# A change to a kernel

A Trainium2 kernel in raw Bass. Each change is traced through the code before it is run; then its result is given, and at the end why.

## The inputs

From the reference program:

~~~python
kernel_name = 'mk_rec_standalone_d1_rec_r8_67ad18'
~~~

The reference program's inputs, by name, type and shape:

~~~text
r_coords: float32 [2048, 10, 2]
r_region_idx: int32 [2048, 10]
r_poi_idx: int32 [2048, 10]
r_car_idx: int32 [2048]
r_week_idx: int32 [2048]
r_time_idx: int32 [2048]
L0_rec_region_tbl: float32 [1250, 8]
L0_rec_poi_tbl: float32 [64, 4]
L0_rec_car_tbl: float32 [62500, 16]
L0_rec_week_tbl: float32 [7, 3]
L0_rec_time_tbl: float32 [1440, 8]
L0_rec_W_rp: float32 [12, 32]
L0_rec_b_rp: float32 [32]
L0_rec_W_co: float32 [2, 8]
L0_rec_b_co: float32 [8]
L0_rec_conv_w: float32 [3, 40, 32]
L0_rec_conv_b: float32 [32]
L0_rec_Wih0: float32 [1024, 59]
L0_rec_Whh0: float32 [1024, 256]
L0_rec_bih0: float32 [1024]
L0_rec_bhh0: float32 [1024]
L0_rec_Wih1: float32 [1024, 256]
L0_rec_Whh1: float32 [1024, 256]
L0_rec_bih1: float32 [1024]
L0_rec_bhh1: float32 [1024]
L0_rec_W1: float32 [256, 512]
L0_rec_b1: float32 [512]
L0_rec_W2: float32 [512, 1024]
L0_rec_b2: float32 [1024]
L0_rec_W3: float32 [1024, 512]
L0_rec_b3: float32 [512]
~~~

## The kernel

This version passes the check below. Parts that the changes do not touch are left out, as marked.

~~~python
from contextlib import ExitStack
import concourse.bass as bass
from concourse import mybir
F32 = mybir.dt.float32
F32R = mybir.dt.float32r
F16 = mybir.dt.float16
BF16 = mybir.dt.bfloat16
I32 = mybir.dt.int32
ALU = mybir.AluOpType
ACT = mybir.ActivationFunctionType
AX = mybir.AxisListType
P = 128
NCOL = 512
GATE_I, GATE_F, GATE_G, GATE_O = range(4)
GATE_ORDER = (GATE_I, GATE_G, GATE_F, GATE_O)
HI, LO = 0, 1
DMA = 16
EXP_ONE = 1 << 23
EXP_MASK = 0x7F800000
EXP_LEAST = 121 * EXP_ONE
SCALE_FROM = (127 + 14 + 127) * EXP_ONE
UNSCALE_BY = 14 * EXP_ONE
PAIR = 2
PAIR_WIN = 4
HOT_STEPS = 6
class Cell:
    def __init__(self, layer, t, counts, bank0, before, slots=None, first=False, last=False, batch=None,
                 x_part=None):
        self.layer, self.t, self.first, self.last = layer, t, first, last
        self.batch, self.x_part = batch, x_part
        self.left = None
        self.leaves = False
        self.opening = False
        self.opens_f = layer == 0 and isinstance(t, int) and t == 1
        self.tile, self.half, self.rec, self.split = counts
        self.bank0 = bank0
        self.before = before
        self.read_slot, self.write_slot = slots if slots else ((t + 1) % 2, t % 2)
        self.gates = [g for g in GATE_ORDER if not (first and g == GATE_F)]
    def place(self, j, g):
        return j * len(self.gates) + self.gates.index(g)
    def bank(self, j, g):
        return (self.bank0 + self.place(j, g)) % 4
class Base:
    def __init__(self, n, steps, reg):
        self.batch = n
        tiles, halves = 8 * steps - 2, 2 * steps
        self.tiles, self.halves, self.recs = reg(n * tiles), reg(n * halves), reg(n * (halves - 2))
    def tile(self, t):
        return self.tiles + (8 * t - 2 if t else 0)
    def counts(self, layer, t):
        rec = self.recs + (2 * t - 2 if t else 0)
        return self.tile(t), self.halves + 2 * t, rec, (self.halves if layer == 0 else self.recs) + 2 * t
def plain(v):
    return v
def make_cell(base, layer, t, bank0, before, last_t):
    x_part = {(0, 0): 0, (0, 1): 1, (0, 2): 1}.get((layer, t))
    return Cell(layer, t, base.counts(layer, t), bank0, before, first=(t == 0), last=(layer == 1 and t == last_t),
                batch=base.batch, x_part=x_part)
def opening_cells(steps):
    base = Base(0, steps, plain)
    first = make_cell(base, 0, 0, 0, None, steps - 1)
    first.opening = True
    second = make_cell(base, 0, 1, 6 % 4, (0, base.tile(1)), steps - 1)
    second.x_part = None
    return first, second
def stages(eng, nbatch, steps):
    snap = eng.snap
    last_t = steps - 1
    tiles = 8 * steps - 2
    def cell(base, layer, t, bank0, before):
        return "cell", make_cell(base, layer, t, bank0, before, last_t)
    def body(n, following):
        reg = plain if isinstance(n, int) else snap
        base = Base(n, steps, reg)
        bank = 14 % 4
        yield cell(base, 1, 0, bank, (0, base.tile(2)))
        bank = (bank + 6) % 4
        yield cell(base, 0, 2, bank, (1, base.tile(1)))
        yield cell(base, 1, 1, bank, (0, base.tile(3)))
        yield cell(base, 0, 3, bank, (1, base.tile(2)))
        yield "turn", n, 1
        yield "conv", n, 1
        yield cell(base, 1, 2, bank, (0, base.tile(4)))
        with eng.Fori(0, steps - 6) as u:
            t = snap(u + 4)
            even, odd = snap(t % 2), snap((u + 1) % 2)
            tile, half = snap(base.tiles + u * 8 + 22), snap(base.halves + u * 2 + 6)
            rec = snap(base.recs + u * 2 + 4)
            yield "cell", Cell(0, t, (tile + 8, half + 2, rec + 2, half + 2), bank, (1, tile), slots=(odd, even),
                               batch=n, x_part=2)
            yield "cell", Cell(1, None, (tile, half, rec, rec + 2), bank, (0, tile + 16), slots=(even, odd))
        yield cell(base, 0, last_t - 1, bank, (1, base.tile(last_t - 2)))
        if following:
            yield "turn", n + 1, 0
            yield "turn_emb", n + 1
        yield cell(base, 1, last_t - 2, bank, (0, base.tile(last_t)))
        yield cell(base, 0, last_t, bank, (1, base.tile(last_t - 1)))
        if following:
            yield "conv", n + 1, 0
            yield "emb_gates", n + 1, 0
        upper = cell(base, 1, last_t - 1, bank, (0, base.tiles + tiles))
        upper[1].leaves = following
        yield upper
        before = (0, base.tiles + tiles)
        if following:
            yield "emb_gates", n + 1, 1
            after = Base(n + 1, steps, reg)
            opening = cell(after, 0, 0, bank, (1, base.tile(last_t)))
            opening[1].left = upper[1]
            yield opening
            bank = (bank + 6) % 4
            before = (0, after.tile(1))
            yield "emb_gates", n + 1, 2
            yield cell(base, 1, last_t, bank, before)
            yield cell(after, 0, 1, bank, (1, base.tiles + tiles))
        else:
            yield cell(base, 1, last_t, bank, (1, base.tile(last_t)))
        yield "head", n
    assert tiles * 2 % 4 == 0 and steps > 6
    with eng.Fori(0, nbatch - 1) as n:
        yield from body(n, True)
    yield from body(nbatch - 1, False)
def build(nc, d):
    B, T, _ = d["r_coords"].shape
    REG, D_REG = d["region_tbl"].shape
    POI, D_POI = d["poi_tbl"].shape
    CAR, D_CAR = d["car_tbl"].shape
    WEEK, D_WEEK = d["week_tbl"].shape
    TIME, D_TIME = d["time_tbl"].shape
    D_RP = d["W_rp"].shape[1]
    D_CO = d["W_co"].shape[1]
    TAPS, D_NV, D_CONV = d["conv_w"].shape
    D_FEAT = D_REG + D_POI + 2
    D_EMB = D_CAR + D_WEEK + D_TIME
    D_X = D_CONV + D_EMB
    GATES, H = d["Whh0"].shape
    HK = H // P
    M = GATES // P
    D1, D2, D3 = d["W1"].shape[1], d["W2"].shape[1], d["W3"].shape[1]
    K1, K2, O = D1 // P, D2 // P, D3 // P
    STEPS = T - TAPS + 1
    NB = B // NCOL
    GR = NCOL // P
    TT = P // D_CONV
    CH = STEPS // TT
    WIN = (TT + TAPS - 1)
    KF = WIN * D_FEAT
    KP = PAIR_WIN * D_FEAT
    Q = 32
    HALF = NCOL // 2
    assert HK == 2 and M == 8 and CH == 2 and D_RP + D_CO == D_NV and D_CONV == Q and D_EMB <= Q
    assert POI & (POI - 1) == 0 and TT == 2 * PAIR and PAIR_WIN == PAIR + TAPS - 1 and HOT_STEPS == WIN
    assert K1 == 4 and K2 == 8 and O == 4
    with ExitStack() as ctx:
        def sb(name, shape, dt, stack=ctx):
            return stack.enter_context(nc.sbuf_tensor(name, shape, dt))
        def sem(name):
            return ctx.enter_context(nc.semaphore(name))
# ... lines 160 to 165 left out
        feat = sb("feat", [P, GR, T, D_FEAT], F32)
        emb = sb("emb", [P, GR, 4, Q], F32)
        feat_t = sb("feat_t", [KF, CH, NCOL], F32)
        relu_part = sb("relu_part", [P, NCOL], F32)
# ... lines 170 to 195 left out
        with ExitStack() as early:
            poi_all = sb("poi_all", [POI, NCOL, T], I32, early)
            poi_hot = sb("poi_hot", [POI, NCOL, HOT_STEPS], BF16, early)
            PAD = (WIN - 1) * D_FEAT
# ... lines 200 to 207 left out
            poi_number = sb("poi_number", [POI, 1], F32, early)
        x_in = sb("x_in", [3 * Q, STEPS, NCOL], F32R)
        emb_gates = sb("emb_gates", [P, M, NCOL], F32)
        gates, cell_c, tanh_c, h_part = [], [], [], []
        def layer_buffers(layer):
            gates.append(sb(f"gates{layer}", [P, HK, 4, NCOL], F32))
            cell_c.append(sb(f"cell_c{layer}", [P, HK, NCOL], F32))
            tanh_c.append(sb(f"tanh_c{layer}", [P, HK, NCOL], F32))
            h_part.append(sb(f"h_part{layer}", [P, 2, 2, HK, NCOL], F16))
# ... lines 217 to 235 left out
        acc = ctx.enter_context(nc.psum_tensor("acc", [P, 4, NCOL], F32))
        aux = ctx.enter_context(nc.psum_tensor("aux", [P, 4, NCOL], F32))
# ... lines 238 to 244 left out
        w1_in, w2_in, b2_in, w3_in, b3_in = (sem("w1_in"), [sem("w2_in0"), sem("w2_in1")], sem("b2_in"), sem("w3_in"),
                                             sem("b3_in"))
        rows_first_in, rows_in = sem("rows_first_in"), [sem("rows0_in"), sem("rows1_in")]
        emb_rows_in = sem("emb_rows_in")
        zeroed, proj_zeroed = sem("zeroed"), sem("proj_zeroed")
        ident_zero, ident_ready = sem("ident_zero"), sem("ident_ready")
# ... lines 251 to 258 left out
        wx_acc, wx_hi_put, wx_lo_put = sem("wx_acc"), sem("wx_hi_put"), sem("wx_lo_put")
        emb_copied = sem("emb_copied")
        band_acc, band_put = sem("band_acc"), sem("band_put")
        w1_turned, w1_put = sem("w1_turned"), sem("w1_put")
# ... lines 263 to 274 left out
        def both(name):
            return [sem(f"{name}{layer}") for layer in range(2)]
        gate_acc, gate_act = both("gate_acc"), both("gate_act")
        gate_sum = sem("gate_sum")
        ig_done, fc_done, c_done, tanh_c_done = both("ig_done"), both("fc_done"), both("c_done"), both("tanh_c_done")
# ... lines 280 to 283 left out
        OPENING_TILES = 6
        OWN_STEPS = (WIN, T - WIN)
        tables = {"region": d["region_tbl"], "poi": d["poi_tbl"], "car": d["car_tbl"],
                  "week": d["week_tbl"], "time": d["time_tbl"]}
        EMB_PARTS = [[(j, g, i) for i, g in enumerate((GATE_I, GATE_G, GATE_O))] for j in range(HK)]
        EMB_PARTS.append([(j, GATE_F, 2 * j) for j in range(HK)])
        EMB_BEFORE = (0, 3, 6)
        QUARTERS = [(k, q) for k in range(HK) for q in range(2)]
        WH_BANKS = ((0, 1, 2, 3), (2, 0, 1, 3), (0, 1, 2, 3))
        acc_read = (gate_sum, gate_act[1])
        PAIR_DMAS = 3 * PAIR * 2
        def x_count(part, n):
            return ((n * 3 + PAIR_DMAS) * DMA, (n * 3 * (TT - 1) + PAIR_DMAS) * DMA, (n + 1) * (3 * TT * DMA))[part]
        def is_first(n):
            return isinstance(n, int) and n == 0
        def rows_count(n, c):
            if c == 0:
                return (n * (2 * GR * WIN) + GR * (WIN - PAIR_WIN)) * DMA
            return (n + 1) * (2 * GR * (T - WIN) * DMA)
        def chunk_of(n, c):
            return n * CH + c + 1
        block = ctx.enter_context(nc.Block())
        def put_x(eng, t, rows, chunk_cols, cols, put):
            for q, part in enumerate((conv_hi, conv_lo, conv_hi)):
                eng.dma_start(x_in[q * Q:(q + 1) * Q, t, cols].bitcast(F32),
                              part[rows, :, :].rearrange("p c n -> p (c n)")[:, chunk_cols].bitcast(F32)
                              ).then_inc(put, DMA)
        def put_pair(eng, s):
            for k in range(PAIR):
                for half in range(2):
                    row = (half * PAIR + k) * D_CONV
                    put_x(eng, s * PAIR + k, slice(row, row + D_CONV), slice(s * HALF, (s + 1) * HALF),
                          slice(half * HALF, (half + 1) * HALF), x_put[s])
        @block.sync
        def _(sp):
            def load(out, src, loaded):
                sp.dma_start(out, src, allow_slow_non_contiguous=True).then_inc(loaded, DMA)
            def load_rows(k):
                load(idx_raw[k][:, :, :].rearrange("p (n g) t -> p n g t", g=GR),
                     d[f"r_{k}_idx"].rearrange("(n p g) t -> p n g t", p=P, g=GR), idx_in[k])
            load_rows("region")
            for k in ("car", "week", "time"):
                load(idx_raw[k][:, :, 0].rearrange("p (n g) -> p n g", g=GR),
                     d[f"r_{k}_idx"].rearrange("(n p g) -> p n g", p=P, g=GR), idx_in[k])
            load(w1_nat[:, :, :], d["W1"].rearrange("(a p) n -> p a n", p=P), w1_in)
            load(w1_t[:, :, H], d["b1"].rearrange("(k p) -> p k", p=P), w1_in)
            w2_rows = d["W2"].rearrange("(k p) n -> p k n", p=P)
            load(w2[:, :, 0:D2 // 2], w2_rows[:, :, 0:D2 // 2], w2_in[0])
            load(w_nat[0][:, :, :], d["Whh0"].rearrange("(m p) k -> p m k", p=P), w_in[0])
            load(w2[:, :, D2 // 2:D2], w2_rows[:, :, D2 // 2:D2], w2_in[1])
            load(w3[:, :, :], d["W3"].rearrange("(k p) n -> p k n", p=P), w3_in)
            for i, k in ((1, "Wih1"), (2, "Whh1")):
                load(w_nat[i][:, :, :], d[k].rearrange("(m p) k -> p m k", p=P), w_in[i])
            load_rows("poi")
            for s in range(2):
                sp.wait_ge(conv_hi_put, s + 1)
                sp.wait_ge(conv_lo_put, s + 1)
                put_pair(sp, s)
            out_rows = d["out"].rearrange("(n p g) o -> p n g o", p=P, g=GR)
            for stage in stages(sp, NB, STEPS):
                kind = stage[0]
                if kind == "conv":
                    n, c = stage[1:]
                    sp.wait_ge(conv_hi_put, chunk_of(n, c) + 1)
                    sp.wait_ge(conv_lo_put, chunk_of(n, c) + 1)
                    for k in range(TT):
                        t = c * TT + k
                        put_x(sp, t, slice(k * D_CONV, (k + 1) * D_CONV), slice(c * NCOL, (c + 1) * NCOL),
                              slice(0, NCOL), x_put[0 if t == 0 else c + 1])
                elif kind == "head":
                    n = stage[1]
                    for g in range(GR):
                        sp.wait_ge(y_put, n * GR + g + 1)
                        sp.dma_start(out_rows[:, n, g, :], y[:, g, :]).then_inc(y_out, DMA)
                    sp.wait_ge(y_out, (n + 1) * GR * DMA)
                    sp.sem_inc(y_free, 1)
            sp.wait_ge(y_out, NB * GR * DMA)
        @block.gpsimd
        def _(pool):
            nc.gpsimd.memset(proj_t[:, :], 0.0).then_inc(proj_zeroed, 1)
            nc.gpsimd.memset(ident[:, :], 0.0).then_inc(ident_zero, 1)
            pool.wait_ge(ident_zero, 1)
            nc.gpsimd.affine_select(out=ident[:, :], in_=ident[:, :], compare_op=ALU.not_equal, fill=1.0,
                                    base=0, pattern=[[-1, P]], channel_multiplier=1).then_inc(ident_ready, 1)
            nc.gpsimd.iota(poi_number[:, :], pattern=[[0, 1]], base=0, channel_multiplier=1,
                           allow_small_or_imprecise_dtypes=True).then_inc(number_ready, 1)
            nc.gpsimd.memset(wx_rep[:, :, 3:7, D_EMB:Q], 0.0).then_inc(wx_copied, 1)
            nc.gpsimd.memset(emb[:, :, 0, D_EMB:Q], 0.0).then_inc(zeroed, 1)
            pool.wait_ge(zeroed, 1)
            for n in range(NB):
                def gather(k, out, g, t, landed):
                    pool.indirect_dma_start(out, None, tables[k],
                                            bass.IndirectOffsetOnAxis(ap=idx[k][:, n * GR + g, t:t + 1], axis=0)
                                            ).then_inc(landed, DMA)
                def gather_steps(begin, end, poi, landed):
                    for t in range(begin, end):
                        for g in range(GR):
                            gather("region", feat[:, g, t, 0:D_REG], g, t, landed)
                            if poi:
                                gather("poi", feat[:, g, t, D_REG:D_REG + D_POI], g, t, landed)
                def copy_coords():
                    nc.gpsimd.tensor_copy(feat[:, :, :, D_REG + D_POI:D_FEAT],
                                          coords[:, n * GR:(n + 1) * GR, :].rearrange("p g (t c) -> p g t c", c=2)
                                          ).then_inc(coords_put, 1)
                def gather_emb():
                    for g in range(GR):
                        gather("car", emb[:, g, 0, 0:D_CAR], g, 0, emb_rows_in)
                        gather("week", emb[:, g, 0, D_CAR:D_CAR + D_WEEK], g, 0, emb_rows_in)
                        gather("time", emb[:, g, 0, D_CAR + D_WEEK:D_EMB], g, 0, emb_rows_in)
                if n == 0:
                    pool.wait_ge(idx_ready, 1)
                    gather_steps(0, PAIR_WIN, False, rows_first_in)
                    pool.wait_ge(coords_in, DMA)
                    copy_coords()
                    pool.wait_ge(idx_ready, 4)
                    gather_emb()
                    gather_steps(PAIR_WIN, WIN, False, rows_in[0])
                    pool.wait_ge(idx_ready, 5)
                    gather_steps(WIN, T, True, rows_in[1])
                else:
                    for c in range(CH):
                        pool.wait_ge(turned[c], n)
                    copy_coords()
                    gather_steps(0, WIN, True, rows_in[0])
                    pool.wait_ge(emb_turned, n)
                    gather_emb()
                    gather_steps(WIN, T, True, rows_in[1])
                    pool.wait_ge(emb_rows_in, (n + 1) * (3 * GR * DMA))
                    nc.gpsimd.tensor_copy(emb[:, :, 1:4, :],
                                          emb[:, :, 0, :].unsqueeze(2).to_broadcast([P, GR, 3, Q])
                                          ).then_inc(emb_copied, 1)
        @block.scalar
        def _(act):
            def load(out, src, loaded):
                act.dma_start(out, src, allow_slow_non_contiguous=True).then_inc(loaded, DMA)
            nc.scalar.preload_act_table(ACT.Sigmoid)
            act.wait_ge(proj_zeroed, 1)
            load(proj_t[0:D_RP, PAD:PAD + D_REG + D_POI], d["W_rp"].rearrange("i o -> o i"), proj_in)
            load(proj_t[D_RP:D_NV, PAD + D_REG + D_POI:PAD + D_FEAT], d["W_co"].rearrange("i o -> o i"), proj_in)
            load(conv_w[:, :, :], d["conv_w"].rearrange("k i o -> i k o"), proj_in)
            load(proj_bias[0:D_RP, 0], d["b_rp"], proj_in)
            load(proj_bias[D_RP:D_NV, 0], d["b_co"], proj_in)
            for k in range(TT):
                load(conv_b[k * D_CONV:(k + 1) * D_CONV, 0], d["conv_b"], proj_in)
            load(poi_all[:, :, :].rearrange("k b t -> k (b t)"),
                 d["r_poi_idx"][0:NCOL, :].rearrange("(a b) t -> a (b t)", a=1).partition_broadcast(POI)[:, 0, :],
                 poi_all_in)
            load(poi_tbl[:, :], d["poi_tbl"], poi_tbl_in)
            load(wx_nat[:, :, 0:D_X], d["Wih0"].rearrange("(m p) k -> p m k", p=P), wx_in)
            load(coords[:, :, :].rearrange("p (n g) x -> p n g x", g=GR),
                 d["r_coords"].rearrange("(n p g) t c -> p n g (t c)", p=P, g=GR), coords_in)
            load(b2_col[:, :], d["b2"].rearrange("(k p) -> p k", p=P), b2_in)
            def put_w12(m):
                bank = acc[:, (m + 2) % 4, :]
                act.wait_ge(w12_acc, m + 1)
                nc.scalar.copy(w12_t[:, m, 0:H], bank[:, 0:H]).then_inc(w12_put, 1)
                nc.scalar.activation(w12_t[:, m, H:H + 1], bank[:, H:H + 1], ACT.Identity,
                                     bias=b2_col[:, m:m + 1]).then_inc(w12_put, 1)
            def put_wh_hi(i):
                for a, (k, q) in enumerate(QUARTERS):
                    act.wait_ge(wh_acc, 4 * i + a + 1)
                    nc.scalar.copy(wh[:, i, HI, k, q * NCOL:(q + 1) * NCOL], aux[:, WH_BANKS[i][a], :]
                                   ).then_inc(wh_hi_put, 1)
            def put_wx_hi():
                for b in range(4):
                    act.wait_ge(wx_acc, b + 1)
                    out, rows = (wx, 3 * Q) if b < 2 else (we, 4 * Q)
                    nc.scalar.copy(out[0:rows, b % 2 * NCOL:(b % 2 + 1) * NCOL], aux[0:rows, b, :]
                                   ).then_inc(wx_hi_put, 1)
            def put_head_t(o):
                act.wait_ge(head_t_acc, o + 1)
                nc.scalar.copy(head_t[:, o, :], acc[:, o, 0:H + 1]).then_inc(head_t_put, 1)
            def put_turned(out, source, ready, count, put):
                act.wait_ge(ready, count)
                nc.scalar.copy(out, source).then_inc(put, 1)
            def elu_parts(chunk, cols):
                act.wait_ge(conv_acc, chunk + 1)
                if is_first(chunk):
                    act.wait_ge(band_put, 3)
                else:
                    act.wait_ge(conv_lo_put, chunk)
                nc.scalar.activation(neg_part[:, cols], aux[:, 3, cols], ACT.Relu,
# ... lines 466 to 471 left out
            def emb_tanhs(n, source):
                act.wait_ge(emb_turned, n + 1)
                if not is_first(n):
                    act.wait_ge(emb_ready, n * 2)
                nc.scalar.activation(emb_tanh[:, :], source, ACT.Tanh).then_inc(emb_act, 1)
            def put_emb_gates(n, part):
                for i, (j, g, bank) in enumerate(EMB_PARTS[part]):
                    act.wait_ge(emb_gates_acc, n * M + EMB_BEFORE[part] + i + 1)
                    nc.scalar.copy(emb_gates[:, g * HK + j, :], aux[:, bank, :]).then_inc(emb_gates_put, 1)
            def cell_acts(s):
                layer = s.layer
                for j in range(HK):
                    if layer == 1:
                        act.wait_ge(h_done[1], ahead + s.half + j - 1)
                    for g in s.gates:
                        count = s.tile + s.place(j, g) + 1
                        if layer == 0 and not s.opening:
                            act.wait_ge(gate_sum, count)
                            source = gates[0][:, j, g, :]
                        else:
                            act.wait_ge(gate_acc[layer], count)
                            source = acc[:, s.bank(j, g), :]
                        m = g * HK + j
                        nc.scalar.activation(gates[layer][:, j, g, :], source,
                                             ACT.Tanh if g == GATE_G else ACT.Sigmoid,
                                             bias=gate_bias[:, layer, m:m + 1],
                                             scale=unscale[:, layer, m:m + 1]).then_inc(gate_act[layer], 1)
                    act.wait_ge(c_done[layer], s.half + j + 1)
                    nc.scalar.activation(tanh_c[layer][:, j, :], cell_c[layer][:, j, :], ACT.Tanh
                                         ).then_inc(tanh_c_done[layer], 1)
            act.wait_ge(wx_in, DMA)
            for k, first_col, copies, width in ((0, 0, 3, D_CONV), (3, D_CONV, 4, D_EMB)):
                nc.scalar.copy(wx_rep[:, :, k:k + copies, 0:width],
                               wx_nat[:, :, first_col:first_col + width].unsqueeze(2)
                               .to_broadcast([P, M, copies, width])).then_inc(wx_copied, 1)
            for b in range(2):
                act.wait_ge(w1_turned, b + 1)
# ... lines 509 to 513 left out
            load(b3_row[:, :], d["b3"].rearrange("(a n) -> a n", a=1).partition_broadcast(P)[:, 0, :], b3_in)
            act.wait_ge(b2_in, DMA)
            for m in range(4):
                put_w12(m)
# ... lines 518 to 533 left out
            act.wait_ge(bias_ready, 1)
            first, second = opening_cells(STEPS)
            cell_acts(first)
            for part in range(3):
# ... lines 538 to 541 left out
            cell_acts(second)
            for stage in stages(act, NB, STEPS):
                kind = stage[0]
                if kind == "turn":
# ... lines 546 to 556 left out
        def _(dve):
# ... lines 558 to 560 left out
            def indices(i, k, rows):
                dve.wait_ge(idx_in[k], DMA)
                raw = idx_raw[k]
                wrap = idx_wrap[:, :, 0:raw.shape[2]]
# ... lines 565 to 573 left out
            def row_scales(layer, matrices, steps):
                for i in matrices:
                    dve.wait_ge(w_in[i], DMA)
                    nc.vector.tensor_reduce(row_max[:, i, :], w_nat[i][:, :, :], AX.X, ALU.max,
                                            apply_absolute_value=True).then_inc(prep, 1)
                steps += len(matrices)
                dve.wait_ge(prep, steps)
                if len(matrices) == 2:
                    nc.vector.tensor_tensor(row_max[:, 1, :], row_max[:, 1, :], row_max[:, 2, :], ALU.max
                                            ).then_inc(prep, 1)
                    steps += 1
                    dve.wait_ge(prep, steps)
                bits = exp_bits[:, layer, :]
                nc.vector.tensor_scalar(bits, row_max[:, layer, :].bitcast(I32), EXP_MASK, None,
                                        ALU.bitwise_and).then_inc(prep, 1)
                dve.wait_ge(prep, steps + 1)
                nc.vector.tensor_scalar(bits, bits, float(EXP_LEAST), None, ALU.max).then_inc(prep, 1)
                dve.wait_ge(prep, steps + 2)
                nc.vector.tensor_scalar(row_scale[:, layer, :].bitcast(I32), bits, -1.0, float(SCALE_FROM),
                                        ALU.mult, ALU.add).then_inc(prep, 1)
                nc.vector.tensor_scalar(unscale[:, layer, :].bitcast(I32), bits, float(-UNSCALE_BY), None,
                                        ALU.add).then_inc(prep, 1)
                dve.wait_ge(prep, steps + 4)
                if layer == 0:
                    dve.wait_ge(ident_ready, 1)
                nc.vector.tensor_tensor(diag[layer][:, :, :], ident[:, :].unsqueeze(1).to_broadcast([P, M, P]),
                                        row_scale[:, layer, :].unsqueeze(2).to_broadcast([P, M, P]), ALU.mult
                                        ).then_inc(diag_ready, 1)
            def put_wh_lo(i):
                for a, (k, q) in enumerate(QUARTERS):
                    cols = slice(q * NCOL, (q + 1) * NCOL)
                    dve.wait_ge(wh_hi_put, 4 * i + a + 1)
                    nc.vector.tensor_tensor(wh[:, i, LO, k, cols], aux[:, WH_BANKS[i][a], :], wh[:, i, HI, k, cols],
                                            ALU.subtract).then_inc(wh_lo_put, 1)
            def put_wx_lo():
                for b in range(4):
                    out, rows = (wx, 3 * Q) if b < 2 else (we, 4 * Q)
                    cols = slice(b % 2 * NCOL, (b % 2 + 1) * NCOL)
                    dve.wait_ge(wx_hi_put, b + 1)
                    nc.vector.tensor_tensor(out[2 * Q:rows, cols], aux[2 * Q:rows, b, :],
                                            out[2 * Q:rows, cols].bitcast(F32), ALU.subtract).then_inc(wx_lo_put, 1)
            def put_band():
                dve.wait_ge(band_acc, 2)
                nc.vector.tensor_copy(conv_band[:, :], aux[0:KF, 0, 0:P]).then_inc(band_put, 1)
                nc.vector.tensor_tensor(conv_bias[:, :], aux[:, 1, 0:1], conv_b[:, :], ALU.add).then_inc(band_put, 1)
                dve.wait_ge(band_put, 2)
                nc.vector.tensor_scalar(conv_bias_neg[:, :], conv_bias[:, :], -1.0, None, ALU.mult
                                        ).then_inc(band_put, 1)
            def poi_one_hot():
                clamped = poi_all[:, :, 0:HOT_STEPS]
                dve.wait_ge(poi_all_in, DMA)
                nc.vector.tensor_scalar(clamped, clamped, float(-POI), float(POI - 1), ALU.max, ALU.min
                                        ).then_inc(poi_step, 1)
                dve.wait_ge(poi_step, 1)
                nc.vector.tensor_scalar(clamped, clamped, POI - 1, None, ALU.bitwise_and).then_inc(poi_step, 1)
                dve.wait_ge(poi_step, 2)
                dve.wait_ge(number_ready, 1)
                nc.vector.tensor_scalar(poi_hot[:, :, :], clamped, poi_number[:, 0:1], None, ALU.is_equal
                                        ).then_inc(poi_hot_ready, 1)
                dve.wait_ge(poi_tbl_in, DMA)
                rest = poi_tbl
                for k in range(3):
                    nc.vector.tensor_copy(poi_part[:, k, :], rest[:, :] if k == 0 else poi_rest[:, k - 1, :]
                                          ).then_inc(poi_hot_ready, 1)
                    if k < 2:
                        dve.wait_ge(poi_hot_ready, k + 2)
                        nc.vector.tensor_tensor(poi_rest[:, k, :], rest[:, :] if k == 0 else poi_rest[:, k - 1, :],
                                                poi_part[:, k, :], ALU.subtract).then_inc(poi_step, 1)
                        dve.wait_ge(poi_step, k + 3)
            def put_poi():
                dve.wait_ge(poi_acc, 1)
                part_rows = aux[:, 0, 0:GR * HOT_STEPS * 3 * D_POI].rearrange("p (r s) -> p r s", s=3 * D_POI)
                nc.vector.tensor_copy(poi_sum[:, :, :], part_rows[:, :, 2 * D_POI:3 * D_POI]).then_inc(poi_step, 1)
                dve.wait_ge(poi_step, 5)
                nc.vector.tensor_tensor(poi_sum[:, :, :], poi_sum[:, :, :], part_rows[:, :, D_POI:2 * D_POI],
                                        ALU.add).then_inc(poi_step, 1)
                dve.wait_ge(poi_step, 6)
                nc.vector.tensor_tensor(feat[:, :, 0:HOT_STEPS, D_REG:D_REG + D_POI],
                                        poi_sum[:, :, :].rearrange("p (g t) f -> p g t f", g=GR),
                                        part_rows[:, :, 0:D_POI].rearrange("p (g t) f -> p g t f", g=GR),
                                        ALU.add).then_inc(poi_put, 1)
# ... lines 655 to 675 left out
            def split_emb(n):
                dve.wait_ge(emb_act, n + 1)
                nc.vector.tensor_copy(emb_in[:, :], emb_tanh[:, :]).then_inc(emb_step, 1)
                dve.wait_ge(emb_step, n + 1)
                for q in (1, 3):
                    rows = slice(q * Q, (q + 1) * Q)
                    nc.vector.tensor_tensor(emb_in[rows, :], emb_tanh[rows, :], emb_in[rows, :].bitcast(F32),
                                            ALU.subtract).then_inc(emb_ready, 1)
            def add_embeddings(s, j, g):
                dve.wait_ge(gate_acc[0], s.tile + s.place(j, g) + 1)
                nc.vector.tensor_tensor(gates[0][:, j, g, :], acc[:, s.bank(j, g), :], emb_gates[:, g * HK + j, :],
                                        ALU.add).then_inc(gate_sum, 1)
            def sums(s, j):
                dve.wait_ge(emb_gates_put, s.batch * M + EMB_BEFORE[j + 1])
                for g in s.gates:
                    add_embeddings(s, j, g)
            def update_c(s, layer, j):
                tile = s.tile + j * len(s.gates)
                c = cell_c[layer][:, j, :]
                i_gate, f_gate, g_gate = (gates[layer][:, j, g, :] for g in (GATE_I, GATE_F, GATE_G))
                if layer == 0 and not s.first:
                    if s.opens_f:
                        dve.wait_ge(emb_gates_put, (s.batch + 1) * M)
                    for g in s.gates[0:-1]:
                        add_embeddings(s, j, g)
                dve.wait_ge(gate_act[layer], tile + 2)
                if s.first:
                    nc.vector.tensor_tensor(c, i_gate, g_gate, ALU.mult).then_inc(c_done[layer], 1)
                else:
                    nc.vector.tensor_tensor(ig[:, j, :], i_gate, g_gate, ALU.mult).then_inc(ig_done[layer], 1)
                if not s.first:
                    if layer == 0:
                        add_embeddings(s, j, GATE_O)
                    dve.wait_ge(gate_act[layer], tile + 3)
                    nc.vector.tensor_tensor(c, f_gate, c, ALU.mult).then_inc(fc_done[layer], 1)
                    dve.wait_ge(ig_done[layer], s.rec + (j + 1))
                    dve.wait_ge(fc_done[layer], s.rec + (j + 1))
                    nc.vector.tensor_tensor(c, c, ig[:, j, :], ALU.add).then_inc(c_done[layer], 1)
            def update_h(s, layer, j):
                split = s.split + j
                o_gate, th = gates[layer][:, j, GATE_O, :], tanh_c[layer][:, j, :]
                dve.wait_ge(gate_act[layer], s.tile + (j + 1) * len(s.gates))
                dve.wait_ge(tanh_c_done[layer], s.half + (j + 1))
                if s.last:
# ... lines 720 to 734 left out
            def cell(s):
                layer = s.layer
                if s.first and layer == 0:
                    if not s.opening:
                        sums(s, 0)
                    if s.left is not None:
                        update_h(s.left, 1, 1)
                    update_c(s, layer, 0)
                    if not s.opening:
                        sums(s, 1)
                    update_c(s, layer, 1)
                    update_h(s, layer, 0)
                    update_h(s, layer, 1)
                elif layer == 0:
# ... lines 749 to 751 left out
                    update_h(s, layer, 1)
                else:
                    update_c(s, layer, 0)
                    update_h(s, layer, 0)
                    update_c(s, layer, 1)
                    if not s.leaves:
                        update_h(s, layer, 1)
            indices(0, "region", REG)
# ... lines 760 to 768 left out
            row_scales(1, (1, 2), 5)
            dve.wait_ge(bias_loaded, 4 * DMA)
            nc.vector.tensor_tensor(gate_bias[:, :, :], bias_in[:, :, 0, :], bias_in[:, :, 1, :],
                                    ALU.add).then_inc(bias_ready, 1)
# ... lines 773 to 779 left out
            dve.wait_ge(head_acc, HK + 1)
            dve.wait_ge(b3_in, DMA)
            nc.vector.tensor_tensor(b_head[:, :], acc[:, 2, :], b3_row[:, :], ALU.add).then_inc(head_bias_put, 1)
            dve.wait_ge(emb_rows_in, 3 * GR * DMA)
            nc.vector.tensor_copy(emb[:, :, 1:4, :], emb[:, :, 0, :].unsqueeze(2).to_broadcast([P, GR, 3, Q])
                                  ).then_inc(emb_copied, 1)
            split_emb(0)
            first, second = opening_cells(STEPS)
            cell(first)
            put_wh_lo(2)
            elu(1, slice(0, HALF), (0, slice(HALF, NCOL)), ())
            cell(second)
            for stage in stages(dve, NB, STEPS):
                kind = stage[0]
                if kind == "turn_emb":
                    split_emb(stage[1])
                elif kind == "conv":
                    n, c = stage[1:]
                    if c == 0:
                        free = [(i, x_count(i, n - 1)) for i in (0, 1)]
                    else:
                        free = []
                    elu(chunk_of(n, c), slice(0, NCOL), (c, slice(0, NCOL)), free)
# ... lines 803 to 812 left out
        def _(pe):
            def product_w12(m):
                pe.wait_ge(w2_in[m // 4], DMA)
                if m >= 4:
                    pe.wait_ge(w12_put, 2 * (m - 3))
                for k in range(K1):
                    mm = nc.tensor.matmul(acc[:, (m + 2) % 4, 0:H + 1], w2[:, k, m * P:(m + 1) * P], w1_t[:, k, :],
                                          start=(k == 0), stop=(k == K1 - 1))
                mm.then_inc(w12_acc, 1)
            def turn_wh(i, free):
                layer = 0 if i == 0 else 1
                pe.wait_ge(w_in[i], DMA)
                pe.wait_ge(diag_ready, layer + 1)
                for a, (k, q) in enumerate(QUARTERS):
                    pe.wait_ge(*free[a])
                    for b in range(4):
                        m = 4 * q + b
                        mm = nc.tensor.matmul(aux[:, WH_BANKS[i][a], b * P:(b + 1) * P],
                                              w_nat[i][:, m, k * P:(k + 1) * P], diag[layer][:, m, :],
                                              start=True, stop=True)
                    mm.then_inc(wh_acc, 1)
            def turn_wx():
                pe.wait_ge(wx_copied, 3)
                for b in range(4):
                    first_copy, copies = (0, 3) if b < 2 else (3, 4)
                    pe.wait_ge(wh_lo_put, b + 1)
                    for i in range(4):
                        m = b % 2 * 4 + i
                        mm = nc.tensor.matmul(aux[0:copies * Q, b, i * P:(i + 1) * P],
                                              wx_rep[:, m, first_copy:first_copy + copies, :]
                                              .rearrange("p c k -> p (c k)"), diag[0][:, m, :],
                                              start=True, stop=True)
                    mm.then_inc(wx_acc, 1)
            def band():
                pe.wait_ge(proj_in, (5 + TT) * DMA)
                for s in range(TT):
                    for k in range(TAPS):
                        at = PAD - (s + k) * D_FEAT
                        mm = nc.tensor.matmul(aux[0:KF, 0, s * D_CONV:(s + 1) * D_CONV], proj_t[:, at:at + KF],
                                              conv_w[:, k, :], start=(k == 0), stop=(k == TAPS - 1))
                mm.then_inc(band_acc, 1)
# ... lines 854 to 858 left out
            def poi_rows():
                pe.wait_ge(wx_lo_put, 1)
                pe.wait_ge(poi_hot_ready, 4)
                hot = poi_hot[:, :, :].rearrange("k (p g) t -> k g t p", g=GR)
                for g in range(GR):
                    for t in range(HOT_STEPS):
                        at = (g * HOT_STEPS + t) * 3 * D_POI
                        mm = nc.tensor.matmul(aux[:, 0, at:at + 3 * D_POI], hot[:, g, t, :],
                                              poi_part[:, :, :].rearrange("k s f -> k (s f)"), start=True, stop=True)
                mm.then_inc(poi_acc, 1)
            def product_head_t(o):
                if o == 0:
                    pe.wait_ge(w12_put, 2 * K2)
                    pe.wait_ge(w3_in, DMA)
                for k in range(K2):
                    mm = nc.tensor.matmul(acc[:, o, 0:H + 1], w3[:, k, o * P:(o + 1) * P], w12_t[:, k, :],
                                          start=(k == 0), stop=(k == K2 - 1))
                mm.then_inc(head_t_acc, 1)
            def turn_head():
                pe.wait_ge(head_t_put, O)
                for a in range(HK):
                    for o in range(O):
                        mm = nc.tensor.transpose(acc[:, a, o * P:(o + 1) * P], head_t[:, o, a * P:(a + 1) * P],
                                                 ident[:, :])
                    mm.then_inc(head_acc, 1)
                for o in range(O):
                    mm = nc.tensor.matmul(acc[:, 2, o * P:(o + 1) * P],
                                          head_t[:, o, H:H + 1].to_broadcast([P, P]), ident[:, :],
                                          start=True, stop=True)
                mm.then_inc(head_acc, 1)
            def turn_steps(bank, begin, steps, done):
                for g in range(GR):
                    mm = nc.tensor.transpose(aux[0:steps * D_FEAT, bank, g * P:(g + 1) * P],
                                             feat[:, g, begin:begin + steps, :].rearrange("p t f -> p (t f)"),
                                             ident[:, :])
                mm.then_inc(done, 1)
            def turn_emb(out):
                for g in range(GR):
                    mm = nc.tensor.transpose(out[:, g * P:(g + 1) * P],
                                             emb[:, g, :, :].rearrange("p q f -> p (q f)"), ident[:, :])
                mm.then_inc(emb_turned, 1)
            def conv_pair(s):
                for half in range(2):
                    mm = nc.tensor.matmul(aux[half * 2 * D_CONV:(half + 1) * 2 * D_CONV, 3, 0:HALF],
                                          conv_band[0:KP, 0:2 * D_CONV], feat_t[0:KP, s, half * HALF:(half + 1) * HALF],
                                          start=True, stop=True)
                mm.then_inc(conv_acc, 1)
            def emb_product(n, part):
                for j, g, bank in EMB_PARTS[part]:
                    m = g * HK + j
                    nc.tensor.matmul(aux[:, bank, :], we[:, m * P:(m + 1) * P], emb_in[:, :],
                                     start=True, stop=True).then_inc(emb_gates_acc, 1)
            def cell(s):
                layer = s.layer
                own_w = 2 * layer
                if s.x_part is not None:
                    pe.wait_ge(x_put[s.x_part], x_count(s.x_part, s.batch))
                for j in range(HK):
                    for g in s.gates:
# ... lines 918 to 929 left out
                        elif place >= 4:
                            pe.wait_ge(acc_read[layer], s.tile + (place - 3))
                        else:
                            before_layer, before_end = s.before
                            if isinstance(before_end, int) and before_layer == 0 and before_end == OPENING_TILES:
                                pe.wait_ge(gate_act[0], before_end + (place - 3))
                            else:
                                pe.wait_ge(acc_read[before_layer], before_end + (place - 3))
                        if layer == 0:
# ... lines 939 to 951 left out
                        if not s.first:
                            for c in range(HK):
                                if opens:
                                    pe.wait_ge(h_done[layer], s.half + (c - 1 + (ahead if layer == 1 else 0)))
                                for a, b in ((HI, HI), (HI, LO), (LO, HI)):
                                    mm = nc.tensor.matmul(bank, wh[:, own_w, a, c, rows],
                                                          h_part[layer][:, s.read_slot, b, c, :],
                                                          start=False, stop=(c == HK - 1 and a == LO))
                        mm.then_inc(gate_acc[layer], 1)
            pe.wait_ge(ident_ready, 1)
            pe.wait_ge(w1_in, 2 * DMA)
            for k in range(K1):
                for a in range(HK):
# ... lines 965 to 978 left out
            product_head_t(1)
            pe.wait_ge(rows_first_in, GR * PAIR_WIN * DMA)
            pe.wait_ge(coords_put, 1)
            pe.wait_ge(poi_put, 1)
# ... lines 983 to 991 left out
            turn_head()
            pe.wait_ge(emb_copied, 1)
            turn_emb(acc[:, 3, :])
            pe.wait_ge(emb_ready, 2)
            first, second = opening_cells(STEPS)
            cell(first)
            for part in range(3):
                pe.wait_ge(wh_lo_put, 8) if part == 0 else pe.wait_ge(emb_gates_put, EMB_BEFORE[part])
                emb_product(0, part)
            turn_wh(2, [(emb_gates_put, M)] * 3 + [(wh_lo_put, 8)])
            pe.wait_ge(rows_in[0], rows_count(0, 0))
            pe.wait_ge(wh_lo_put, 9)
            turn_steps(0, PAIR, PAIR_WIN, turned[0])
# ... lines 1005 to 1008 left out
            for stage in stages(pe, NB, STEPS):
                kind = stage[0]
                if kind == "turn":
                    n, c = stage[1:]
                    pe.wait_ge(rows_in[c], rows_count(n, c))
                    pe.wait_ge(coords_put, n + 1)
                    turn_steps(c, c * TT, WIN, turned[c])
                elif kind == "turn_emb":
                    n = stage[1]
                    pe.wait_ge(emb_copied, n + 1)
                    turn_emb(aux[:, 2, :])
                elif kind == "emb_gates":
# ... lines 1021 to 1034 left out
                elif kind == "head":
                    n = stage[1]
                    for c in range(HK):
                        pe.wait_ge(h_done[1], n * (HK * STEPS) + (ahead + HK * STEPS + c - 1))
                        for g in range(GR):
                            for a, b in ((HI, HI), (HI, LO), (LO, HI)):
# ... lines 1041 to 1045 left out
_PREFIX = "L0_rec_"
_OUT = (2048, 512)
def kernel(**inputs):
# ... lines 1049 to 1054 left out
    for name, value in inputs.items():
        a = _np.ascontiguousarray(value)
        arrays[f"in_{name}"] = a
        tensors[name.replace(_PREFIX, "")] = nc.dram_tensor(f"in_{name}", a.shape, _mybir.dt.from_np(a.dtype),
                                                            kind="ExternalInput").ap()
    tensors["out"] = nc.dram_tensor("out_0", _OUT, _mybir.dt.from_np(_np.dtype("float32")),
# ... lines 1061 to 1064 left out
~~~

## The check

Each version is built for the chip and then run in the instruction-level simulator with its race detector on. The run must end, and the outputs must be finite and agree with the reference within bounds. A version can fail by a data race, a semaphore race, a deadlock, NaN or inf, wrong values, a read of memory that it has not written, or a refusal by the build. The simulator fills memory that was never written with NaN and refuses most reads of bytes that still belong to an earlier tile.

## Change 1, to the kernel above

~~~diff
--- before.py
+++ after.py
@@ -370,8 +370,22 @@
             nc.gpsimd.memset(wx_rep[:, :, 3:7, D_EMB:Q], 0.0).then_inc(wx_copied, 1)
             nc.gpsimd.memset(emb[:, :, 0, D_EMB:Q], 0.0).then_inc(zeroed, 1)
             pool.wait_ge(zeroed, 1)
+            def pace(n, cells):
+                base = Base(n - 1, STEPS, plain)
+                for layer, t in cells:
+                    begin, tiles = (base.tile(t), 8) if t < STEPS else (Base(n, STEPS, plain).tile(t - STEPS),
+                                                                        6 if t == STEPS else 8)
+                    for k in range(tiles):
+                        yield layer, begin + k + 1
             for n in range(NB):
+                tiles = None
+                def wait_tile():
+                    if tiles is not None:
+                        at = next(tiles, None)
+                        if at is not None:
+                            pool.wait_ge(gate_acc[at[0]], at[1])
                 def gather(k, out, g, t, landed):
+                    wait_tile()
                     pool.indirect_dma_start(out, None, tables[k],
                                             bass.IndirectOffsetOnAxis(ap=idx[k][:, n * GR + g, t:t + 1], axis=0)
                                             ).then_inc(landed, DMA)
@@ -390,6 +404,11 @@
                         gather("car", emb[:, g, 0, 0:D_CAR], g, 0, emb_rows_in)
                         gather("week", emb[:, g, 0, D_CAR:D_CAR + D_WEEK], g, 0, emb_rows_in)
                         gather("time", emb[:, g, 0, D_CAR + D_WEEK:D_EMB], g, 0, emb_rows_in)
+                def copy_emb():
+                    pool.wait_ge(emb_rows_in, (n + 1) * (3 * GR * DMA))
+                    nc.gpsimd.tensor_copy(emb[:, :, 1:4, :],
+                                          emb[:, :, 0, :].unsqueeze(2).to_broadcast([P, GR, 3, Q])
+                                          ).then_inc(emb_copied, 1)
                 if n == 0:
                     pool.wait_ge(idx_ready, 1)
                     gather_steps(0, PAIR_WIN, False, rows_first_in)
@@ -404,14 +423,15 @@
                     for c in range(CH):
                         pool.wait_ge(turned[c], n)
                     copy_coords()
-                    gather_steps(0, WIN, True, rows_in[0])
                     pool.wait_ge(emb_turned, n)
                     gather_emb()
+                    begun = list(pace(n, [(1, 2), (0, 4), (1, 3), (0, 5), (1, 4)]))
+                    tiles = (begun[i * len(begun) // (2 * GR * WIN)] for i in range(2 * GR * WIN))
+                    gather_steps(0, WIN, True, rows_in[0])
+                    tiles = None
+                    copy_emb()
+                    tiles = pace(n, [(1, 5), (0, 7), (1, 6), (0, 8)])
                     gather_steps(WIN, T, True, rows_in[1])
-                    pool.wait_ge(emb_rows_in, (n + 1) * (3 * GR * DMA))
-                    nc.gpsimd.tensor_copy(emb[:, :, 1:4, :],
-                                          emb[:, :, 0, :].unsqueeze(2).to_broadcast([P, GR, 3, Q])
-                                          ).then_inc(emb_copied, 1)
         @block.scalar
         def _(act):
             def load(out, src, loaded):
~~~

### Trace

1. The hunks in order.
- Hunk one adds `pace`, a Python generator of `(layer, count)` pairs built with `Base`. It also adds `wait_tile`, which issues `pool.wait_ge(gate_acc[at[0]], at[1])`, and calls it before each `indirect_dma_start`. New semaphore waits on Pool: `gate_acc[0]` and `gate_acc[1]`.
- Hunk two adds `copy_emb`: a wait on `emb_rows_in`, then a copy from `emb[:, :, 0, :]` to `emb[:, :, 1:4, :]`, incrementing `emb_copied`.
- Hunk three, for `n >= 1`, moves `emb_turned` and `gather_emb` ahead of the chunk 0 gathers, paces those gathers, moves the copy between the two chunks, and paces the chunk 1 gathers.

2. Constants. `PAIR_WIN == PAIR + TAPS - 1` gives TAPS = 3. `TT` = 128/32 = 4. `CH == 2` gives STEPS = 8, WIN = 6, T = 10. GR = 4, and B = 2048 (from `_OUT`) gives NB = 4 if the batch is cut into NCOL = 512. Tiles per batch: 8*8-2 = 62.

3. Python scoping of `tiles`. `pace` assigns its own local `tiles`. `wait_tile` reads the enclosing `tiles` of the Pool function, assigned at the top of each trip and again between the gather groups, so the closure sees the current value. For n = 0 it is None: no wait is added. The conditional in `pace` parses as one tuple or the other, so t < 8 gives 8 tiles and t = 8 gives `Base(n).tile(0)` with 6. `n` is a parameter there, bound at the call. `begun` is a list, not rebound while its generator is consumed. No name error.

4. Do the pace counts match what PE increments? PE does `mm.then_inc(gate_acc[layer], 1)` once per tile, and DVE waits `gate_acc[0] >= s.tile + s.place(j, g) + 1`. `pace` yields `begin + k + 1`, the same form. For n = 1: (1,2) gives 15..22, (0,4) gives 31..38, (1,3) gives 23..30, (0,5) gives 39..46, (1,4) gives 31..38. Second group: (1,5) 39..46, (0,7) 55..62, (1,6) 47..54, (0,8) 63..68. For n = 3 the last is 62*3+6 = 192, below the 248 tiles of four batches. All are reached by cells that exist, because `body(n, True)` runs for n = 0..2 and emits the following batch's opening cell.

5. Numbers of gathers. Chunk 0: 6*4*2 = 48, mapped by `begun[i * 40 // 48]`; i = 0 gives 0, i = 24 gives 20, i = 47 gives 39. No index error. Chunk 1: 4*4*2 = 32 against 8+8+8+6 = 30 entries; the last two get `next(tiles, None)` = None and go without a wait. `gather_emb` runs while `tiles` is None. No StopIteration escapes.

6. Does a chunk 0 wait close a cycle? PE's order in body(m), m = n-1, is: (1,0), (0,2), (1,1), (0,3), turn (m,1), conv, (1,2), then the loop (0,4), (1,3), (0,5), (1,4), then (0,6), turn (n,0), turn_emb n, (1,5), (0,7), conv (n,0), emb_gates, (1,6), emb_gates, opening (n;0,0), emb_gates, (1,7), (n;0,1). PE needs `rows_in[0]` of batch n at turn (n,0). The latest chunk 0 pace is (1,4), issued two cells earlier. Those cells need only rows and x of batch m. So PE reaches (1,4) without the paced gathers, and the 48 then finish before turn (n,0) is served. No cycle.

7. What of `emb_copied`? PE waits `emb_copied >= n + 1` at turn_emb n, before (1,5). In Pool `copy_emb()` stands after the chunk 0 gathers, with `tiles = None`, and before the first (1,5) wait. Its own wait, `(n + 1) * 192`, counts only the 12 gathers per batch already issued. Had the copy stayed at the end, the (1,5) waits would have locked against turn_emb; the move to the middle is what prevents that.

8. Do the chunk 1 paces close a cycle? The latest is tile 6 of (n;0,0). That cell needs x_put[0] from conv (n,0), hence `rows_in[0]`, `coords_put` n+1 and the embedding gates: all Pool work earlier in the trip. `rows_in[1]` for batch n is needed only at `"turn", n, 1` in body(n), after (n;0,3). The opening cell is ahead of it on PE. Of the cells between, (1,7) is still batch m's, and (n;0,1), (n;1,0), up to (n;0,3), use chunk 0's four steps. No cycle. ACT and DVE do not wait on `rows_in[1]` in the printed lines; `elu` and parts of `elu_parts` and `cell` are left out, but the hunks touch none of them.

9. The moved `emb_turned >= n` wait: for n = 1 it is met by PE's opening `turn_emb(acc[:, 3, :])`. For n = 2 it is met in body(0), well before `turned[1] >= 2` of body(1), which Pool waits on already. It cannot stall anything.

10. Overwrites of `emb`. `gather_emb` writes columns of copy 0. Earlier readers: DVE's (or Pool's) copy for the preceding batch, then PE's transposes. PE waits `emb_copied`, so `emb_turned >= n` covers both. The copy to 1:4 follows the same wait, and its source is covered by the full `emb_rows_in` count. The Trainium skill on DMA says only the full increment of 16 per DMA shows that data has landed; here all 12*16 are required. The padding columns come from the Pool memset guarded by `zeroed`. Closed by those waits.

11. Overwrites of `feat`. Both `turned[c] >= n` waits still precede `copy_coords` and every gather of the trip. Coordinates and gathers write different columns. Chunk 0 rows of steps 4 and 5 are also read by turn (n,1), and turn (n-1,1) is covered by `turned[1]`. Does moving chunk 1's gathers later harm turn (n,0)? It reads steps 0..5 only; chunk 1 writes 6..9. No overlap.

12. Semaphore race on shared counts. `gate_acc` is incremented only by PE matmuls, and the Trainium skill on TensorE says matmuls complete in program order, so a count names one tile. For `emb_rows_in`, batch n+1's gathers sit behind Pool's own wait for batch n and behind `emb_turned`, so DVE's wait at 192 cannot be met by batch 1. For `rows_in[c]`, the next batch's increments sit behind `turned[c]`, which follows PE's wait. Unambiguous.

13. Legality. Pool gains plain waits only; the copy is SBUF to SBUF on Pool as before, so its lack of a PSUM port is not touched. No space is added. The copy's neighbours on Pool are gathers into `feat`, disjoint from `emb`.

14. Weighing. The riskiest new item is Pool's wait on PE progress, (1,4) before turn (n,0) and (n;0,0) before the end of chunk 1; PE's stage order and `copy_emb()` placed before the second pacing close it. The riskiest memory access is the earlier `gather_emb`, closed by `pool.wait_ge(emb_turned, n)`. No fault was found; the forecast is a pass.

Verdict before the run: it passes the check (chance of passing: 94 in 100).

### Result

The version passed the check. It also gave the right result on a Trainium2 chip.

## Why change 1 passed

A near version deadlocked:

~~~text
DeadlockException: Deadlock detected!
simulate(): machine quiescent with 16 timeline(s) still parked — deadlock:
  Core 0: PL waits for PE, PE waits for PL.
  The program has branches, so an instruction said to be still to come may never run.
  Core 0: PL is stuck at I-672 (RegisterMove, just before kernel.py:389): gate_acc1 (Sem182) is 38 and must be >= 39. PE I-4685 (Matmult, kernel.py:965) adds 1 on each pass of its loop, and PE is stuck in that loop at I-5547; 107 more instructions would add to it.
  Core 0: PE is stuck at I-5547 (Matmult, kernel.py:914): emb_copied (Sem146) is 1 and must be >= 2. PL I-797 (TensorCopy, kernel.py:429) would add 1, but comes 64 instructions a
~~~

From that version to this one:

~~~diff
--- before.py
+++ after.py
@@ -405,4 +405,9 @@
                         gather("week", emb[:, g, 0, D_CAR:D_CAR + D_WEEK], g, 0, emb_rows_in)
                         gather("time", emb[:, g, 0, D_CAR + D_WEEK:D_EMB], g, 0, emb_rows_in)
+                def copy_emb():
+                    pool.wait_ge(emb_rows_in, (n + 1) * (3 * GR * DMA))
+                    nc.gpsimd.tensor_copy(emb[:, :, 1:4, :],
+                                          emb[:, :, 0, :].unsqueeze(2).to_broadcast([P, GR, 3, Q])
+                                          ).then_inc(emb_copied, 1)
                 if n == 0:
                     pool.wait_ge(idx_ready, 1)
@@ -419,15 +424,13 @@
                         pool.wait_ge(turned[c], n)
                     copy_coords()
-                    tiles = pace(n, [(1, 2), (0, 4), (1, 3), (0, 5), (1, 4), (0, 6)])
+                    pool.wait_ge(emb_turned, n)
+                    gather_emb()
+                    begun = list(pace(n, [(1, 2), (0, 4), (1, 3), (0, 5), (1, 4)]))
+                    tiles = (begun[i * len(begun) // (2 * GR * WIN)] for i in range(2 * GR * WIN))
                     gather_steps(0, WIN, True, rows_in[0])
                     tiles = None
-                    pool.wait_ge(emb_turned, n)
-                    gather_emb()
+                    copy_emb()
                     tiles = pace(n, [(1, 5), (0, 7), (1, 6), (0, 8)])
                     gather_steps(WIN, T, True, rows_in[1])
-                    pool.wait_ge(emb_rows_in, (n + 1) * (3 * GR * DMA))
-                    nc.gpsimd.tensor_copy(emb[:, :, 1:4, :],
-                                          emb[:, :, 0, :].unsqueeze(2).to_broadcast([P, GR, 3, Q])
-                                          ).then_inc(emb_copied, 1)
         @block.scalar
         def _(act):
~~~

The weak place is Pool waiting on PE progress while PE waits on Pool. In `body(n)` PE meets `"turn_emb", n + 1`, whose handler takes that number as its own `n` and runs `pe.wait_ge(emb_copied, n + 1)`, before cell (1,5). In Pool, `copy_emb()` now stands before `tiles = pace(n, [(1, 5), (0, 7), (1, 6), (0, 8)])`, so the copy that raises `emb_copied` is issued before Pool waits for any (1,5) tile. Its own wait, on `emb_rows_in`, counts gathers already issued.

The near version had the copy after the chunk 1 gathers. Its message fits n = 1 exactly. Layer 1 step 4 ends at tile 38, and (1,5) begins at 39. Pool is stuck because `gate_acc1` "is 38 and must be >= 39"; PE is stuck because `emb_copied` "is 1 and must be >= 2", with the Pool `TensorCopy` still to come.

Chunk 0 pacing stops at (1,4), which PE issues before `"turn", n + 1, 0`. Chunk 1 pacing stops at the next batch's opening cell, which needs that batch's `rows_in[0]`, coordinates and embedding copy, all issued by Pool before the chunk 1 gathers, and not its `rows_in[1]`. The rule comes from the code's stage order and the message: a paced wait may name only tiles that PE issues before its first wait on the work held behind that wait.

The trace in hindsight. The forecast was right. Step 7 decided it: it placed the copy against turn_emb and (1,5), and predicted the near version's deadlock. Steps 6 and 8 closed the other two cycles. No step's conclusion is false. Step 12 gives one reason too many: Pool has no wait of its own on `emb_rows_in` for batch 0; `pool.wait_ge(emb_turned, n)` already keeps batch 1's gathers from meeting DVE's wait at 192. Recounted: 40 entries over 48 chunk 0 gathers, 30 over 32 in chunk 1, last index 39, last count 192 of 248. Step 8 leans partly on `elu`, `elu_parts` and `cell`, left out in whole or in part, and says so; the passing run settles its doubt about a hang on the simulator, and the chip run gave the right result.

To carry over. When a queue's gathers are paced by another engine's progress counts, check for each paced count that the other engine reaches it before its first wait on anything the paced queue issues later, copies as well as gathers.
